# Duplicating the key tile by DMA instead of ScalarE, and re-spacing the output projection and shift steps across heads

A Trainium2 kernel in raw Bass, reviewed for correctness before it was run.

## The reference

~~~python
import numpy as np
import jax
import jax.numpy as jnp
def _softmax(x, axis=-1):
    return jax.nn.softmax(x, axis=axis)
def _gelu(x):
    return jax.nn.gelu(x, approximate=True)
def _silu(x):
    return jax.nn.silu(x)
def _sigmoid(x):
    return jax.nn.sigmoid(x)
def _layernorm(x, axis=-1, eps=1e-5):
    m = jnp.mean(x, axis=axis, keepdims=True)
    v = jnp.var(x, axis=axis, keepdims=True)
    return (x - m) / jnp.sqrt(v + eps)
def _scatter_add(tgt, idx, src, axis=0):
    return tgt.at[idx].add(src)
def _segment_sum(src, seg, n):
    return jax.ops.segment_sum(src, seg, n)
kernel_name = 'mk_conv_seq_d2_conv_nchw512_606141'
def setup_inputs(seed: int = 0):
    np.random.seed(seed)
    _w = jnp.asarray
    def _rec_inputs():
        import jax
        import jax.numpy as jnp
        _gk = jax.random.key(seed)
        x = 7.22e-05 + 1 * jax.random.normal(jax.random.fold_in(_gk, 1), (16, 512, 32, 32), jnp.float32)
        return x
    x = _rec_inputs()
    def _L0_conv_setup():
        import jax, jax.numpy as jnp
        import numpy as np
        N_HEADS = 8
        D_K = 64
        SCALE = D_K ** (-0.5)
        key = jax.random.key(seed)
        k1, k2, k3, k4, k5 = jax.random.split(key, 5)
        C = 512
        inner = N_HEADS * D_K
        return {'x': jax.random.normal(k1, (16, C, 32, 32), dtype=jnp.float32), 'W_qkv': jax.random.normal(k2, (C, 3 * inner), dtype=jnp.float32) * C ** (-0.5), 'b_qkv': jax.random.normal(k3, (3 * inner,), dtype=jnp.float32) * 0.02, 'W_out': jax.random.normal(k4, (inner, C), dtype=jnp.float32) * inner ** (-0.5), 'b_out': jax.random.normal(k5, (C,), dtype=jnp.float32) * 0.02}
    _L0_conv_all = _L0_conv_setup()
    _L0_conv_in = {k: v for k, v in _L0_conv_all.items() if k in ('W_qkv', 'b_qkv', 'W_out', 'b_out', )}
    del _L0_conv_all
    def _L1_conv_setup():
        import jax, jax.numpy as jnp
        import numpy as np
        BN_EPS = 1e-05
        def relu6(v):
            return jnp.clip(v, 0.0, 6.0)
        key = jax.random.key(seed)
        ks = jax.random.split(key, 7)
        C, R = (512, 128)
        B, H, W = (8, 128, 128)
        x = jax.random.normal(ks[0], (B, C, H, W), dtype=jnp.float32)
        w_guide = jax.random.normal(ks[1], (R, C), dtype=jnp.float32) * (1.0 / np.sqrt(C))
        w_fuse = jax.random.normal(ks[2], (C, R), dtype=jnp.float32) * (1.0 / np.sqrt(R))
        bn_gamma = jax.random.normal(ks[3], (C,), dtype=jnp.float32) * 0.1 + 1.0
        bn_beta = jax.random.normal(ks[4], (C,), dtype=jnp.float32) * 0.1
        bn_mean = jax.random.normal(ks[5], (C,), dtype=jnp.float32) * 0.1
        bn_var = jax.random.uniform(ks[6], (C,), dtype=jnp.float32, minval=0.5, maxval=1.5)
        return {'x': x, 'w_guide': w_guide, 'w_fuse': w_fuse, 'bn_gamma': bn_gamma, 'bn_beta': bn_beta, 'bn_mean': bn_mean, 'bn_var': bn_var}
    _L1_conv_all = _L1_conv_setup()
    _L1_conv_in = {k: v for k, v in _L1_conv_all.items() if k in ('w_guide', 'w_fuse', 'bn_gamma', 'bn_beta', 'bn_mean', 'bn_var', )}
    del _L1_conv_all
    return {
        "x": x,
        "L0_conv_W_qkv": _L0_conv_in["W_qkv"],
        "L0_conv_b_qkv": _L0_conv_in["b_qkv"],
        "L0_conv_W_out": _L0_conv_in["W_out"],
        "L0_conv_b_out": _L0_conv_in["b_out"],
        "L1_conv_w_guide": _L1_conv_in["w_guide"],
        "L1_conv_w_fuse": _L1_conv_in["w_fuse"],
        "L1_conv_bn_gamma": _L1_conv_in["bn_gamma"],
        "L1_conv_bn_beta": _L1_conv_in["bn_beta"],
        "L1_conv_bn_mean": _L1_conv_in["bn_mean"],
        "L1_conv_bn_var": _L1_conv_in["bn_var"],
    }
def reference(x, L0_conv_W_qkv, L0_conv_b_qkv, L0_conv_W_out, L0_conv_b_out, L1_conv_w_guide, L1_conv_w_fuse, L1_conv_bn_gamma, L1_conv_bn_beta, L1_conv_bn_mean, L1_conv_bn_var):
    import jax
    import jax.numpy as jnp
    def _L0_conv_ref(x, W_qkv, b_qkv, W_out, b_out):
        import jax, jax.numpy as jnp
        import numpy as np
        N_HEADS = 8
        D_K = 64
        SCALE = D_K ** (-0.5)
        B, C, H, W = x.shape
        N = H * W
        xt = x.reshape(B, C, N).transpose(0, 2, 1)
        qkv = (xt @ W_qkv + b_qkv).reshape(B, N, N_HEADS, 3 * D_K)
        q, k, v = jnp.split(qkv, 3, axis=-1)
        attn = jnp.einsum('bihd,bjhd->bhij', q, k) * SCALE
        attn = jax.nn.softmax(attn, axis=-1)
        res = jnp.einsum('bhij,bjhd->bihd', attn, v).reshape(B, N, N_HEADS * D_K)
        res = res @ W_out + b_out + xt
        return res.transpose(0, 2, 1).reshape(B, C, H, W)
    def _L1_conv_ref(x, w_guide, w_fuse, bn_gamma, bn_beta, bn_mean, bn_var):
        import jax, jax.numpy as jnp
        import numpy as np
        BN_EPS = 1e-05
        def relu6(v):
            return jnp.clip(v, 0.0, 6.0)
        y = jnp.mean(x, axis=(2, 3))
        y = relu6(jnp.einsum('rc,bc->br', w_guide, y))
        y = jnp.einsum('cr,br->bc', w_fuse, y)
        inv_std = jax.lax.rsqrt(bn_var + BN_EPS)
        y = relu6((y - bn_mean) * inv_std * bn_gamma + bn_beta)
        return x + y[:, :, None, None]
    def _gn(v, G=32, eps=1e-5):
        B_, C_, H_, W_ = v.shape
        g = v.reshape(B_, G, C_ // G, H_, W_)
        m = jnp.mean(g, axis=(2, 3, 4), keepdims=True)
        s = jnp.var(g, axis=(2, 3, 4), keepdims=True)
        return ((g - m) / jnp.sqrt(s + eps)).reshape(v.shape)
    def _ln_c(v, eps=1e-6):
        m = jnp.mean(v, axis=1, keepdims=True)
        s = jnp.var(v, axis=1, keepdims=True)
        return (v - m) / jnp.sqrt(s + eps)
    def _ln_t(v, eps=1e-5):
        m = jnp.mean(v, axis=-1, keepdims=True)
        s = jnp.var(v, axis=-1, keepdims=True)
        return (v - m) / jnp.sqrt(s + eps)
    def _to_tokens(v):
        B_, C_, H_, W_ = v.shape
        return v.reshape(B_, C_, H_ * W_).transpose(0, 2, 1)
    def _from_tokens(t, like):
        B_, C_, H_, W_ = like.shape
        return t.transpose(0, 2, 1).reshape(B_, C_, H_, W_)
    x = _L0_conv_ref(x, L0_conv_W_qkv, L0_conv_b_qkv, L0_conv_W_out, L0_conv_b_out)
    x = _L1_conv_ref(x, L1_conv_w_guide, L1_conv_w_fuse, L1_conv_bn_gamma, L1_conv_bn_beta, L1_conv_bn_mean, L1_conv_bn_var)
    return x
_drawn_inputs = setup_inputs
def setup_inputs(seed=0):
    import zlib
    import numpy as np
    out = dict(_drawn_inputs(seed))
    spreads = {}
    factors = {'L1_conv_bn_gamma': 7.99, 'L1_conv_bn_var': 4.537}
    for name, (base, spread) in spreads.items():
        noise = np.random.default_rng([zlib.crc32(name.encode()), seed]).standard_normal(out[name].shape)
        drawn = base * np.exp(spread * noise) if base else spread * noise
        out[name] = jnp.asarray(drawn.astype(out[name].dtype))
    for name, factor in factors.items():
        out[name] = (out[name] * factor).astype(out[name].dtype)
    return out
~~~

## The kernel before

This version passed the check below.

Parts that the change does not touch are left out, as marked.

~~~python
from contextlib import ExitStack
import concourse.bass as bass
from concourse import mybir
P = 128
F32 = mybir.dt.float32
F32R = mybir.dt.float32r
ALU = mybir.AluOpType
ACT = mybir.ActivationFunctionType
AX_X = mybir.AxisListType.X
BATCH, C, TOK = 16, 512, 1024
HEADS, DK, RED = 8, 64, 128
CK = C // P
HALF = TOK // 2
KT = TOK // P
PAIRS = HEADS // 2
UNITS = 2 * KT
STEPS = HEADS * UNITS
QKV = 3 * DK
VW = DK + 1
LAG = 3
SCORE_BANKS, HI_BUFS, LO_BUFS, RAW_BUFS = 3, 4, 3, 3
SCALE = DK ** -0.5
BN_EPS = 1e-5
QK_AT = {0: 0, 3: 1}
MAX_ORDER = [(4 * half + qt, kh) for half in range(2) for kh in range(2) for qt in range(4)]
MAX_FROM = 3
MAX_LATE = MAX_FROM + len(MAX_ORDER) - UNITS
SHIFT1_AT, SHIFT0_AT = 4, 12
OUT_AT = {6: (0, 0), 7: (0, 1), 8: (0, 2), 9: (0, 3), 12: (1, 0), 13: (1, 1), 14: (1, 2), 15: (1, 3)}
POOL_LO = (4, 7, 10, 13)
DEN_AT, RCP_AT, NORM_AT, RES_AT = (11, 3), (13, 5), (0, 8), (1, 9)
X_AT = {6: (5, 8, 11, 14), 7: (1, 4, 7, 10)}
SEAM = [("qk", 0), ("v", 0), ("qk", 1), ("v", 1), ("out", 0, 0), ("v", 2), ("max", 0), ("out", 0, 1), ("max", 1),
        ("v", 3), ("max", 2), ("out", 0, 2), ("max", 3), ("out", 0, 3), ("v", 4), ("max", 4), ("max", 5),
        ("out", 1, 0), ("v", 5), ("max", 6), ("out", 1, 1), ("max", 7), ("out", 1, 2), ("v", 6), ("out", 1, 3),
        ("max", 8), ("max", 9), ("gate1",), ("max", 10), ("max", 11), ("gate2",), ("shift",), ("v", 7), ("max", 12)]
def seam(ends, begins):
    return [i for i in SEAM if (ends if i[0] in ("out", "gate1", "gate2") else begins)]
def beside(h, u):
    items = []
    if u in QK_AT and h + 1 < HEADS:
        items.append(("qk", h + 1, QK_AT[u]))
    if u == SHIFT1_AT:
        items.append(("shift", h, 1))
    if u in OUT_AT and h % 2 == 0 and h > 0:
        items.append(("out", h // 2 - 1, *OUT_AT[u]))
    if u < MAX_LATE:
        items.append(("max", h, u + UNITS - MAX_FROM))
    if u >= MAX_FROM and h + 1 < HEADS:
        items.append(("max", h + 1, u - MAX_FROM))
    if u == SHIFT0_AT and h + 1 < HEADS:
        items.append(("shift", h + 1, 0))
    return items
def lo_done(g):
    pool = g % UNITS in POOL_LO
    return pool, sum((i % UNITS in POOL_LO) == pool for i in range(g + 1))
LO_POOL = HEADS * len(POOL_LO)
LO_DVE = STEPS - LO_POOL
def attention_block_kernel(nc, x, w_qkv, b_qkv, w_out, b_out, w_guide, w_fuse, gamma, beta, mean, var, out):
    x_v = x.rearrange("b (k p) h w -> b p k (h w)", p=P)
    out_v = out.rearrange("b (k p) h w -> b p k (h w)", p=P)
    wq_v = w_qkv.rearrange("(k p) n -> p k n", p=P)
    with ExitStack() as ctx:
        def sb(name, shape, dt=F32):
            return ctx.enter_context(nc.sbuf_tensor(name, shape, dt))
        def sem(name):
            return ctx.enter_context(nc.semaphore(name))
        wqkv_hi = sb("wqkv_hi", [P, CK, 3 * C], F32R)
        wqkv_lo = sb("wqkv_lo", [P, CK, 3 * C], F32R)
        wout_hi = sb("wout_hi", [P, PAIRS, C], F32R)
        wout_lo = sb("wout_lo", [P, PAIRS, C], F32R)
        x_hi = sb("x_hi", [P, CK, TOK], F32R)
        x_lo = sb("x_lo", [P, CK, TOK], F32R)
        x_raw = sb("x_raw", [P, HALF])
        v_hi = sb("v_hi", [P, KT, HEADS * VW], F32R)
        v_lo = sb("v_lo", [P, KT, HEADS * VW], F32R)
        q_both = sb("q_both", [P, 2, TOK], F32R)
        k_twice = sb("k_twice", [P, 2, TOK], F32R)
        k_low = sb("k_low", [P, 2, TOK], F32R)
        q_shift = sb("q_shift", [P, 2, HALF], F32R)
# ... lines 81 to 95 left out
        fuse_t = sb("fuse_t", [P, C])
        b_qk = sb("b_qk", [P, HEADS])
        b_v = sb("b_v", [P, PAIRS])
        b_res = sb("b_res", [P, CK])
# ... lines 100 to 107 left out
        rcp_dram = nc.dram_tensor("rcp_dram", [2, HALF], F32, kind="Internal").ap()
        ps_s = ctx.enter_context(nc.psum_tensor("ps_s", [P, SCORE_BANKS, HALF], F32))
        ps_o = ctx.enter_context(nc.psum_tensor("ps_o", [P, 2, HALF], F32))
        ps_m = ctx.enter_context(nc.psum_tensor("ps_m", [P, 2, HALF], F32))
        ps_p = ctx.enter_context(nc.psum_tensor("ps_p", [P, HALF], F32))
# ... lines 113 to 133 left out
        pv_ps = sem("pv_ps")
        out_ps = sem("out_ps")
        gate1_ps = sem("gate1_ps")
        gate2_ps = sem("gate2_ps")
        qk_hi_done = sem("qk_hi_done")
        v_hi_done = sem("v_hi_done")
        top_row_done = sem("top_row_done")
        p_hi_done = sem("p_hi_done")
        p_raw_done = sem("p_raw_done")
        den_done = sem("den_done")
        res_hi_done = sem("res_hi_done")
        y_done = sem("y_done")
        qk_lo_done = sem("qk_lo_done")
        v_lo_done = sem("v_lo_done")
        max_done = sem("max_done")
        top_done = sem("top_done")
        p_lo_dve = sem("p_lo_dve")
        rcp_done = sem("rcp_done")
        norm_done = sem("norm_done")
        out_done = sem("out_done")
        avg_done = sem("avg_done")
        y1_done = sem("y1_done")
        y2_done = sem("y2_done")
        gate_chain = sem("gate_chain")
        p_lo_pool = sem("p_lo_pool")
        res_lo_done = sem("res_lo_done")
        shift_in = [sem("shift_in0"), sem("shift_in1")]
        den_spread = sem("den_spread")
        rcp_out = sem("rcp_out")
        rcp_in = sem("rcp_in")
        stored = sem("stored")
        half_cols = [slice(0, HALF), slice(HALF, TOK)]
        def rows(h):
            return slice(DK * (h % 2), DK * (h % 2) + DK)
        def last(n, m=1):
            return lambda b, i: b * (n * m) + (i + 1) * m
        n_qk = n_shift = n_head_half = last(2 * HEADS)
        n_pair_half = last(2 * PAIRS)
        n_v = last(KT)
        n_max = last(HEADS * 2 * KT)
        n_top = last(2 * HEADS)
        n_step = last(STEPS)
        n_out = last(PAIRS * 2 * CK)
        n_one = last(1)
        n_x = last(2 * CK)
        n_x_dma = last(2 * CK, 16)
        n_shift_dma = last(HEADS, 32)
        n_head_half_dma = last(2 * HEADS, 16)
        out_i = lambda p, half, m: (p * 2 + half) * CK + m
        block = ctx.enter_context(nc.Block())
        @block.sync
        def _(sp):
            flat = acc[:].rearrange("p k n -> p (k n)")
            def load_first_x(j):
                if j:
                    sp.wait_ge(x_lo_done, j)
                sp.dma_start(x_raw[:, :], x_v[0][:, j // 2, half_cols[j % 2]]).then_inc(x_loaded, 16)
            for part in range(2):
                if part:
# ... lines 193 to 196 left out
                if part == 0:
                    sp.dma_start(bn[:, 0, :], gamma.rearrange("(k p) -> p k", p=P),
                                 allow_slow_non_contiguous=True).then_inc(vec_loaded, 16)
                    sp.dma_start(bn[:, 1, :], beta.rearrange("(k p) -> p k", p=P),
                                 allow_slow_non_contiguous=True).then_inc(vec_loaded, 16)
                    sp.dma_start(bn[:, 2, :], mean.rearrange("(k p) -> p k", p=P),
                                 allow_slow_non_contiguous=True).then_inc(vec_loaded, 16)
                    sp.dma_start(bn[:, 3, :], var.rearrange("(k p) -> p k", p=P),
                                 allow_slow_non_contiguous=True).then_inc(vec_loaded, 16)
                    sp.dma_start(tmp[:, 3, :], b_out.rearrange("(k p) -> p k", p=P),
                                 allow_slow_non_contiguous=True).then_inc(vec_loaded, 16)
                    sp.dma_start(b_qk[:, :], b_qkv.rearrange("(h j) -> j h", j=QKV)[0:P, :],
                                 allow_slow_non_contiguous=True).then_inc(vec_loaded, 16)
                    by_pair = b_qkv.rearrange("(q t j) -> t j q", t=2, j=QKV)
                    for t in range(2):
                        sp.dma_start(b_v[rows(t), :], by_pair[t, P:QKV, :],
                                 allow_slow_non_contiguous=True).then_inc(vec_loaded, 16)
            sp.wait_ge(w_lo_done, 2)
            sp.dma_start(flat[:, 0:PAIRS * C].rearrange("p (q n) -> p q n", q=PAIRS),
                         w_out.rearrange("(q p) n -> p q n", p=P)).then_inc(w_loaded, 16)
            sp.dma_start(flat[:, 2048:2560], w_guide).then_inc(w_loaded, 16)
            sp.dma_start(flat[:, 2560:3072].rearrange("p (k r) -> p k r", k=CK),
                         w_fuse.rearrange("(k p) r -> p k r", p=P)).then_inc(w_loaded, 16)
            def load_x(b, j):
                sp.wait_ge(x_lo_done, n_x(b, j - 1) if j else n_x(b - 1, 2 * CK - 1))
                sp.dma_start(x_raw[:, :], x_v[b][:, j // 2, half_cols[j % 2]]).then_inc(x_loaded, 16)
            def shift_operand(b, h, half):
                sp.wait_ge(top_row_done, n_shift(b, 2 * h + half))
                sp.dma_start(q_shift[0:DK, half, :].bitcast(F32),
                             q_both[0:DK, h % 2, half_cols[half]].bitcast(F32)).then_inc(shift_in[half], 16)
                sp.dma_start(q_shift[DK:DK + 1, half, :].bitcast(F32),
                             top_row[:, half, :].bitcast(F32)).then_inc(shift_in[half], 16)
            def spread_den(b, h, half):
                i = 2 * h + half
                sp.wait_ge(den_done, n_head_half(b, i))
                row = 0 if h % 2 == 0 else 31
                sp.dma_start(den_sp[:, :], den_rows[row:row + 1, :]).then_inc(den_spread, 16)
            def spread_rcp(b, h, half):
                i = 2 * h + half
                sp.wait_ge(rcp_done, n_head_half(b, i))
                sp.dma_start(rcp_dram[half].rearrange("(p a) -> p a", p=P), rcp_sp[:, :]).then_inc(rcp_out, 16)
                sp.wait_ge(rcp_out, n_head_half_dma(b, i))
                sp.dma_start(res[rows(h), half, :], rcp_dram[half].partition_broadcast(DK)).then_inc(rcp_in, 16)
            def attention(b, has_next):
                chunk = 0
                for h in range(HEADS):
                    for u in range(UNITS):
                        for item in beside(h, u):
                            if item[0] == "shift":
                                shift_operand(b, item[1], item[2])
                        if u == DEN_AT[0]:
                            spread_den(b, h, 0)
                        if u == DEN_AT[1] and h:
                            spread_den(b, h - 1, 1)
                        if u == RCP_AT[0]:
                            spread_rcp(b, h, 0)
                        if u == RCP_AT[1] and h:
                            spread_rcp(b, h - 1, 1)
                        if has_next and (h + (u + 2) // UNITS) in X_AT and (u + 2) % UNITS in X_AT[h + (u + 2) // UNITS]:
                            load_x(b + 1, chunk)
                            chunk += 1
            def end(b, has_next, items):
                spread_den(b, HEADS - 1, 1)
                spread_rcp(b, HEADS - 1, 1)
                for item in items:
                    if item[0] == "shift":
                        shift_operand(b + 1, 0, 0)
                for m in range(CK):
                    sp.wait_ge(y_done, b * CK + m + 1)
                    sp.dma_start(out_v[b][:, m, :], acc[:, m, :]).then_inc(stored, 16)
                sp.wait_ge(stored, b * (CK * 16) + CK * 16)
                if has_next:
                    sp.dma_start(acc[:, :, :], x_v[b + 1]).then_inc(acc_loaded, 16)
            for j in range(2, 2 * CK):
                load_first_x(j)
            sp.wait_ge(w_lo_done, 3)
            sp.wait_ge(tr_ps, 2)
            sp.wait_ge(b_ps, 1)
            sp.dma_start(acc[:, :, :], x_v[0]).then_inc(acc_loaded, 16)
            shift_operand(0, 0, 0)
            with sp.Fori(0, BATCH - 1) as b:
                attention(b, True)
                end(b, True, seam(True, True))
            attention(BATCH - 1, False)
            end(BATCH - 1, False, seam(True, False))
        @block.gpsimd
        def _(pool):
            nc.gpsimd.memset(ident[:, :], 0.0).then_inc(consts_done, 1)
            nc.gpsimd.memset(v_hi[:, :, :].bitcast(F32), 1.0).then_inc(consts_done, 1)
            nc.gpsimd.memset(v_lo[:, :, :].bitcast(F32), 0.0).then_inc(consts_done, 1)
            pool.wait_ge(consts_done, 3)
            nc.gpsimd.memset(k_low[DK:P, :, :].bitcast(F32), 1.0).then_inc(consts_done, 1)
            pool.wait_ge(consts_done, 4)
            nc.gpsimd.affine_select(out=ident[:, :], in_=ident[:, :], compare_op=ALU.not_equal, fill=1.0,
                                    base=0, pattern=[[-1, P]], channel_multiplier=1).then_inc(consts_done, 1)
            def split_x(b, j):
                pool.wait_ge(x_hi_done, n_x(b, j))
                cols = (slice(None), j // 2, half_cols[j % 2])
                nc.gpsimd.tensor_tensor(out=x_lo[cols], in0=x_raw[:, :], in1=x_hi[cols].bitcast(F32),
                                        op=ALU.subtract).then_inc(x_lo_done, 1)
            def split_res(b, p, half):
                pool.wait_ge(res_hi_done, n_pair_half(b, 2 * p + half))
                nc.gpsimd.tensor_tensor(out=res_lo[:, half_cols[half]], in0=res[:, half, :],
                                        in1=res_hi[:, half_cols[half]].bitcast(F32),
                                        op=ALU.subtract).then_inc(res_lo_done, 1)
            def attention(b, has_next):
                chunk = 0
                for g in range(STEPS):
                    h, u = divmod(g, UNITS)
                    if lo_done(g)[0]:
# ... lines 307 to 309 left out
                        nc.gpsimd.tensor_tensor(out=p_lo[:, g % LO_BUFS, :], in0=p_raw[:, g % RAW_BUFS, :],
                                                in1=p_hi[:, g % HI_BUFS, :].bitcast(F32),
                                                op=ALU.subtract).then_inc(p_lo_pool, 1)
                    if h and h % 2 == 0 and u in RES_AT:
                        split_res(b, h // 2 - 1, RES_AT.index(u))
                    if has_next and h in X_AT and u in X_AT[h]:
                        split_x(b + 1, chunk)
                        chunk += 1
            def end(b):
                split_res(b, PAIRS - 1, 0)
                split_res(b, PAIRS - 1, 1)
            for j in range(2 * CK):
                split_x(0, j)
            with pool.Fori(0, BATCH - 1) as b:
                attention(b, True)
                end(b)
            attention(BATCH - 1, False)
            end(BATCH - 1)
        @block.scalar
        def _(act):
            flat = acc[:].rearrange("p k n -> p (k n)")
            act.wait_ge(std_in, 1)
            nc.scalar.activation(tmp[:, 1, :], tmp[:, 0, :], ACT.Sqrt).then_inc(std_done, 1)
            def split_x(b, j):
                act.wait_ge(x_loaded, n_x_dma(b, j))
                nc.scalar.activation(x_hi[:, j // 2, half_cols[j % 2]], x_raw[:, :],
                                     ACT.Copy).then_inc(x_hi_done, 1)
            def qk(b, h, half):
                act.wait_ge(qk_ps, n_qk(b, 2 * h + half))
                cols = (h % 2, half_cols[half])
                nc.scalar.activation(q_both[(slice(0, DK), *cols)], ps_p[0:DK, :], ACT.Identity,
                                     bias=b_qk[0:DK, h:h + 1])
                nc.scalar.activation(k_twice[(slice(DK, P), *cols)], ps_p[DK:P, :], ACT.Identity,
                                     bias=b_qk[DK:P, h:h + 1])
                nc.scalar.activation(k_twice[(slice(0, DK), *cols)], ps_p[DK:P, :], ACT.Identity,
                                     bias=b_qk[DK:P, h:h + 1]).then_inc(qk_hi_done, 1)
            def v(b, kt):
                act.wait_ge(v_ps, n_v(b, kt))
                nc.scalar.activation(v_hi[:, kt, :].rearrange("p (h j) -> p h j", j=VW)[:, :, 0:DK],
                                     ps_s[:, kt % SCORE_BANKS, :].rearrange("p (h j) -> p h j", j=DK),
                                     ACT.Copy).then_inc(v_hi_done, 1)
            def shift(b, h, half):
                act.wait_ge(shift_ps, n_shift(b, 2 * h + half))
                if h:
                    act.wait_ge(shift_in[half], n_shift_dma(b, h - 1))
                nc.scalar.activation(top_row[:, half, :], ps_p[0:4, 0:P], ACT.Copy,
                                     scale=-1.0).then_inc(top_row_done, 1)
            def den(b, h, half):
                i = 2 * h + half
                act.wait_ge(pv_ps, n_step(b, h * UNITS + half * KT + KT - 1))
                if i:
                    act.wait_ge(den_spread, n_head_half_dma(b, i - 1))
                at = DK if h % 2 == 0 else DK - 32
                nc.scalar.activation(den_rows[:, :], ps_o[at:at + 32, half, :], ACT.Copy).then_inc(den_done, 1)
            def split_res(b, p, half):
                act.wait_ge(norm_done, n_head_half(b, 2 * (2 * p + 1) + half))
                if p:
                    act.wait_ge(out_ps, n_out(b, out_i(p - 1, half, CK - 1)))
                nc.scalar.activation(res_hi[:, half_cols[half]], res[:, half, :],
                                     ACT.Copy).then_inc(res_hi_done, 1)
            def attention(b, has_next):
                chunk = 0
                for g in range(STEPS):
# ... lines 373 to 386 left out
                    for item in beside(h, u):
                        if item[0] == "qk":
                            qk(b, item[1], item[2])
                        if item[0] == "shift":
                            shift(b, item[1], item[2])
                    if u == DEN_AT[0]:
                        den(b, h, 0)
                    if u == DEN_AT[1] and h:
                        den(b, h - 1, 1)
                    if u in RES_AT and h and h % 2 == 0:
                        split_res(b, h // 2 - 1, RES_AT.index(u))
                    if has_next and h in X_AT and u in X_AT[h]:
                        if chunk == 0:
                            act.wait_ge(qk_ps, n_qk(b, 2 * HEADS - 1))
                        split_x(b + 1, chunk)
                        chunk += 1
            def between(b, nb, items):
                for item in items:
                    if item[0] == "qk":
                        qk(nb, 0, item[1])
                    if item[0] == "v":
                        v(nb, item[1])
# ... lines 409 to 414 left out
            def gate(b):
                act.wait_ge(y2_done, n_one(b, 0))
                for m in range(CK):
                    nc.scalar.activation(acc[:, m, :], acc[:, m, :], ACT.Identity,
                                         bias=y2[:, 3, m:m + 1]).then_inc(y_done, 1)
            for part in range(2):
                act.wait_ge(w_loaded, 16 * (part + 1))
# ... lines 422 to 432 left out
            with act.Fori(0, BATCH - 1) as b:
                attention(b, True)
                den(b, HEADS - 1, 1)
                between(b, b + 1, seam(True, True))
                gate(b)
            attention(BATCH - 1, False)
            den(BATCH - 1, HEADS - 1, 1)
            between(BATCH - 1, BATCH, seam(True, False))
            gate(BATCH - 1)
        @block.vector
        def _(dve):
# ... lines 444 to 473 left out
            dve.wait_ge(b_ps, 1)
            nc.vector.tensor_tensor(out=b_res[:, :], in0=ps_p[:, 0:CK], in1=tmp[:, 3, :],
                                    op=ALU.add).then_inc(b_done, 1)
            def qk(b, h, half):
                dve.wait_ge(qk_hi_done, n_qk(b, 2 * h + half))
                cols = (h % 2, half_cols[half])
                nc.vector.scalar_tensor_tensor(out=q_both[(slice(DK, P), *cols)], in0=ps_p[0:DK, :],
                                               scalar=b_qk[0:DK, h:h + 1],
                                               in1=q_both[(slice(0, DK), *cols)].bitcast(F32),
                                               op0=ALU.add, op1=ALU.subtract)
                nc.vector.scalar_tensor_tensor(out=k_low[(slice(0, DK), *cols)], in0=ps_p[DK:P, :],
                                               scalar=b_qk[DK:P, h:h + 1],
                                               in1=k_twice[(slice(DK, P), *cols)].bitcast(F32),
                                               op0=ALU.add, op1=ALU.subtract).then_inc(qk_lo_done, 1)
            def v(b, kt):
                dve.wait_ge(v_hi_done, n_v(b, kt))
                cols = [t[:, kt, :].rearrange("p (h j) -> p h j", j=VW)[:, :, 0:DK] for t in (v_lo, v_hi)]
                nc.vector.tensor_tensor(out=cols[0],
                                        in0=ps_s[:, kt % SCORE_BANKS, :].rearrange("p (h j) -> p h j", j=DK),
                                        in1=cols[1].bitcast(F32), op=ALU.subtract).then_inc(v_lo_done, 1)
            def row_max(b, h, i):
                qt, kh = MAX_ORDER[i]
# ... lines 496 to 504 left out
            def out_add(b, p, half, m):
# ... lines 506 to 509 left out
                else:
                    dve.wait_ge(out_done, n_out(b, i - 2 * CK))
                to = acc[:, m, half_cols[half]]
                if p < PAIRS - 1:
                    nc.vector.tensor_tensor(out=to, in0=ps_p[:, :], in1=to, op=ALU.add).then_inc(out_done, 1)
                else:
                    nc.vector.scalar_tensor_tensor(out=to, in0=ps_p[:, :], scalar=1.0, in1=to, op0=ALU.mult,
                                                   op1=ALU.add, accum_out=sums[:, m, half:half + 1]).then_inc(out_done, 1)
            def reciprocal(b, h, half):
                dve.wait_ge(den_spread, n_head_half_dma(b, 2 * h + half))
                nc.vector.reciprocal(rcp_sp[:, :], den_sp[:, :]).then_inc(rcp_done, 1)
            def normalise(b, h, half):
                dve.wait_ge(rcp_in, n_head_half_dma(b, 2 * h + half))
                nc.vector.tensor_tensor(out=res[rows(h), half, :], in0=ps_o[rows(h), half, :],
                                        in1=res[rows(h), half, :], op=ALU.mult).then_inc(norm_done, 1)
# ... lines 525 to 533 left out
            def attention(b):
                for g in range(STEPS):
                    h, u = divmod(g, UNITS)
                    if g:
                        p_low(b, g - 1)
                    if u - 1 in QK_AT and h + 1 < HEADS:
                        qk(b, h + 1, QK_AT[u - 1])
                    for item in beside(h, u):
                        if item[0] == "max":
# ... lines 543 to 545 left out
                    if u == RCP_AT[0]:
                        reciprocal(b, h, 0)
                    if u == RCP_AT[1] and h:
                        reciprocal(b, h - 1, 1)
                    if u in NORM_AT and h:
                        normalise(b, h - 1, NORM_AT.index(u))
                p_low(b, STEPS - 1)
            gate_links = 5
            def between(b, nb, items):
                links = [0]
                def chain(ins):
                    links[0] += 1
                    ins.then_inc(gate_chain, 1)
                    dve.wait_ge(gate_chain, b * gate_links + links[0])
                if ("out", 0, 0) in items:
                    normalise(b, HEADS - 1, 0)
                for item in items:
                    if item[0] == "qk":
                        qk(nb, 0, item[1])
                    if item[0] == "v":
                        v(nb, item[1])
                    if item[0] == "max":
                        row_max(nb, 0, item[1])
                    if item == ("out", 0, 0):
                        reciprocal(b, HEADS - 1, 1)
                    if item == ("out", 0, 3):
                        normalise(b, HEADS - 1, 1)
                    if item[0] == "out":
                        out_add(b, PAIRS - 1, item[1], item[2])
# ... lines 575 to 579 left out
                    if item[0] == "gate1":
                        dve.wait_ge(gate1_ps, n_one(b, 0))
                        nc.vector.tensor_scalar(y1[:, :], ps_p[:, 0:1], 0.0, 6.0, ALU.max, ALU.min).then_inc(y1_done, 1)
                    if item[0] == "gate2":
                        dve.wait_ge(gate2_ps, n_one(b, 0))
                        chain(nc.vector.tensor_tensor(out=y2[:, 1, :], in0=ps_p[:, 0:CK], in1=bn_scale[:, :], op=ALU.mult))
                        chain(nc.vector.tensor_tensor(out=y2[:, 2, :], in0=y2[:, 1, :], in1=bn_shift[:, :], op=ALU.add))
                        chain(nc.vector.tensor_scalar(y2[:, 1, :], y2[:, 2, :], 0.0, 6.0, ALU.max, ALU.min))
# ... lines 588 to 597 left out
        def _(pe):
            flat = acc[:].rearrange("p k n -> p (k n)")
            mm = nc.tensor.matmul
            pe.wait_ge(consts_done, 5)
            pe.wait_ge(w_loaded, 16 * 5)
            pe.wait_ge(vec_loaded, 16 * 8)
            for k in range(CK):
                done = nc.tensor.transpose(ps_m[:, 0, k * P:(k + 1) * P], flat[:, 2048 + k * P:2048 + (k + 1) * P], ident[:, :])
# ... lines 606 to 609 left out
            for m in range(CK):
                for q in range(PAIRS):
                    done = mm(ps_p[:, m:m + 1], flat[:, q * C + m * P:q * C + (m + 1) * P], b_v[:, q:q + 1],
                              start=(q == 0), stop=(q == PAIRS - 1))
            done.then_inc(b_ps, 1)
            def split3(to, pairs):
                n = 3 * len(pairs)
                i = 0
                for a_hi, a_lo, b_hi, b_lo in pairs:
                    for a, c in ((a_hi, b_hi), (a_hi, b_lo), (a_lo, b_hi)):
                        done = mm(to, a, c, start=(i == 0), stop=(i == n - 1))
                        i += 1
                return done
            def qk(b, h, half, free):
                free()
                if h == 0:
                    pe.wait_ge(x_lo_done, n_x(b, 2 * CK - 1))
                w, t = slice(h * QKV, h * QKV + P), half_cols[half]
                split3(ps_p[:, :], [(wqkv_hi[:, k, w], wqkv_lo[:, k, w], x_hi[:, k, t], x_lo[:, k, t])
                                    for k in range(CK)]).then_inc(qk_ps, 1)
            def v(b, kt):
                if kt >= SCORE_BANKS:
                    pe.wait_ge(v_lo_done, n_v(b, kt - SCORE_BANKS))
                t = slice(kt * P, (kt + 1) * P)
                w_v = [w[:, :, :].rearrange("p k (h j) -> p k h j", j=QKV)[:, :, :, P:QKV] for w in (wqkv_hi, wqkv_lo)]
                split3(ps_s[:, kt % SCORE_BANKS, :], [(x_hi[:, k, t], x_lo[:, k, t], w_v[0][:, k], w_v[1][:, k])
                                                      for k in range(CK)]).then_inc(v_ps, 1)
            def row_max(b, h, i):
                qt, kh = MAX_ORDER[i]
                if i in (0, 4):
                    pe.wait_ge(qk_lo_done, n_qk(b, 2 * h + i // 4))
                if h or i >= 2:
                    pe.wait_ge(max_done, n_max(b, h * 2 * KT + i - 2))
                mm(ps_m[:, i % 2, :], q_both[:, h % 2, qt * P:(qt + 1) * P],
                   k_twice[:, h % 2, half_cols[kh]], start=True, stop=True).then_inc(max_ps, 1)
            def shift(b, h, half, free):
                free()
                pe.wait_ge(top_done, n_top(b, 2 * h + half))
                nc.tensor.transpose(ps_p[0:4, 0:P], top[:, h % 2, 4 * half:4 * half + 4],
                                    ident[:, :]).then_inc(shift_ps, 1)
            def out_proj(b, p, half, m, free):
                free()
                pe.wait_ge(res_lo_done, n_pair_half(b, 2 * p + half))
                w, t = slice(m * P, (m + 1) * P), half_cols[half]
                split3(ps_p[:, :], [(wout_hi[:, p, w], wout_lo[:, p, w], res_hi[:, t], res_lo[:, t])]).then_inc(out_ps, 1)
            def scores(b, g):
                h, u = divmod(g, UNITS)
                half, kt = divmod(u, KT)
                if g >= SCORE_BANKS:
                    pe.wait_ge(p_raw_done, n_step(b, g - SCORE_BANKS))
                else:
                    pe.wait_ge(v_lo_done, n_v(b, KT - 1))
                if kt == 0:
                    pe.wait_ge(shift_in[half], n_shift_dma(b, h))
                keys = slice(kt * P, (kt + 1) * P)
                to = ps_s[:, g % SCORE_BANKS, :]
                mm(to, k_twice[:, h % 2, keys], q_both[:, h % 2, half_cols[half]], start=True, stop=False)
                mm(to, k_low[0:DK + 1, h % 2, keys], q_shift[0:DK + 1, half, :],
                   start=False, stop=True).then_inc(score_ps, 1)
            def values(b, g):
                h, u = divmod(g, UNITS)
                half, kt = divmod(u, KT)
                if kt == 0 and h:
                    pe.wait_ge(norm_done, n_head_half(b, 2 * (h - 1) + half))
                at = h * VW if h % 2 == 0 else h * VW - DK
                cols = slice(at, at + P)
                to = ps_o[:, half, :]
                pe.wait_ge(p_hi_done, n_step(b, g))
                mm(to, v_hi[:, kt, cols], p_hi[:, g % HI_BUFS, :], start=(kt == 0), stop=False)
                mm(to, v_lo[:, kt, cols], p_hi[:, g % HI_BUFS, :], start=False, stop=False)
                by_pool, n = lo_done(g)
                if by_pool:
                    pe.wait_ge(p_lo_pool, b * LO_POOL + n)
                else:
                    pe.wait_ge(p_lo_dve, b * LO_DVE + n)
                mm(to, v_hi[:, kt, cols], p_lo[:, g % LO_BUFS, :], start=False, stop=(kt == KT - 1)).then_inc(pv_ps, 1)
            reader = [None]
            def free():
                if reader[0]:
                    pe.wait_ge(*reader[0])
            def shared(item, b):
                kind = item[0]
                if kind == "qk":
                    qk(b, item[1], item[2], free)
                    reader[0] = (qk_lo_done, n_qk(b, 2 * item[1] + item[2]))
                if kind == "shift":
                    shift(b, item[1], item[2], free)
# ... lines 697 to 700 left out
            def attention(b):
                reader[0] = (top_row_done, n_shift(b, 0))
                for g in range(STEPS + LAG):
# ... lines 704 to 707 left out
                    if g < STEPS:
                        for item in beside(*divmod(g, UNITS)):
                            if item[0] == "max":
                                row_max(b, item[1], item[2])
                            else:
                                shared(item, b)
            def between(b, nb, items):
                for item in items:
                    if item[0] == "qk":
                        shared(("qk", 0, item[1]), nb)
                    if item[0] == "v":
                        v(nb, item[1])
# ... lines 720 to 725 left out
                    if item[0] == "gate1":
                        free()
                        pe.wait_ge(avg_done, n_one(b, 0))
                        for k in range(CK):
                            done = mm(ps_p[:, 0:1], guide_t[:, k, :], avg[:, k:k + 1], start=(k == 0), stop=(k == CK - 1))
                        done.then_inc(gate1_ps, 1)
                        reader[0] = (y1_done, n_one(b, 0))
                    if item[0] == "gate2":
                        free()
                        for m in range(CK):
                            done = mm(ps_p[:, m:m + 1], fuse_t[:, m * P:(m + 1) * P], y1[:, :], start=True, stop=True)
                        done.then_inc(gate2_ps, 1)
                        reader[0] = (y2_done, n_one(b, 0))
            pe.wait_ge(w_lo_done, 3)
            pe.wait_ge(tr_done, 2)
            reader[0] = (b_done, 1)
            between(0, 0, seam(False, True))
            with pe.Fori(0, BATCH - 1) as b:
                attention(b)
                between(b, b + 1, seam(True, True))
            attention(BATCH - 1)
            between(BATCH - 1, BATCH, seam(True, False))
_INS = ["x", "L0_conv_W_qkv", "L0_conv_b_qkv", "L0_conv_W_out", "L0_conv_b_out", "L1_conv_w_guide", "L1_conv_w_fuse",
        "L1_conv_bn_gamma", "L1_conv_bn_beta", "L1_conv_bn_mean", "L1_conv_bn_var"]
_OUTS = [((16, 512, 32, 32), "float32")]
def kernel(**inputs):
# ... lines 752 to 757 left out
    for name in _INS:
        a = _np.ascontiguousarray(inputs[name])
        arrays[f"in_{name}_dram"] = a
        args.append(nc.dram_tensor(f"in_{name}_dram", a.shape, _mybir.dt.from_np(a.dtype), kind="ExternalInput").ap())
    for i, (shape, dtype) in enumerate(_OUTS):
        dt = _mybir.dt.from_np(_np.dtype(dtype))
        args.append(nc.dram_tensor(f"out_{i}_dram", shape, dt, kind="ExternalOutput").ap())
# ... lines 765 to 768 left out
~~~

## The change

The version takes one of the three PSUM evacuations per query/key half off ScalarE. ScalarE writes keys to the upper 64 partitions of `k_twice`, and a sync-queue DMA (`twice`) copies them to the lower 64, with PE waiting on a new semaphore `k_in` before the row-max matmuls. The four output-projection steps per half are spread over an even and an odd head instead of packing eight into every second head. The second-half shift moves from step 5 to step 6 of the head (`SHIFT1_AT` 4 to 5), and the seam order on the sync queue is adjusted to suit.

~~~diff
--- before.py
+++ after.py
@@ -24,10 +24,10 @@
 QK_AT = {0: 0, 3: 1}
 MAX_ORDER = [(4 * half + qt, kh) for half in range(2) for kh in range(2) for qt in range(4)]
 MAX_FROM = 3
 MAX_LATE = MAX_FROM + len(MAX_ORDER) - UNITS
-SHIFT1_AT, SHIFT0_AT = 4, 12
-OUT_AT = {6: (0, 0), 7: (0, 1), 8: (0, 2), 9: (0, 3), 12: (1, 0), 13: (1, 1), 14: (1, 2), 15: (1, 3)}
+SHIFT1_AT, SHIFT0_AT = 5, 12
+OUT_AT = {7: 0, 9: 1, 11: 2, 14: 3}
 POOL_LO = (4, 7, 10, 13)
 DEN_AT, RCP_AT, NORM_AT, RES_AT = (11, 3), (13, 5), (0, 8), (1, 9)
 X_AT = {6: (5, 8, 11, 14), 7: (1, 4, 7, 10)}
 SEAM = [("qk", 0), ("v", 0), ("qk", 1), ("v", 1), ("out", 0, 0), ("v", 2), ("max", 0), ("out", 0, 1), ("max", 1),
@@ -41,10 +41,10 @@
     if u in QK_AT and h + 1 < HEADS:
         items.append(("qk", h + 1, QK_AT[u]))
     if u == SHIFT1_AT:
         items.append(("shift", h, 1))
-    if u in OUT_AT and h % 2 == 0 and h > 0:
-        items.append(("out", h // 2 - 1, *OUT_AT[u]))
+    if u in OUT_AT and h > 1:
+        items.append(("out", h // 2 - 1, h % 2, OUT_AT[u]))
     if u < MAX_LATE:
         items.append(("max", h, u + UNITS - MAX_FROM))
     if u >= MAX_FROM and h + 1 < HEADS:
         items.append(("max", h + 1, u - MAX_FROM))
@@ -156,8 +156,9 @@
         y2_done = sem("y2_done")
         gate_chain = sem("gate_chain")
         p_lo_pool = sem("p_lo_pool")
         res_lo_done = sem("res_lo_done")
+        k_in = sem("k_in")
         shift_in = [sem("shift_in0"), sem("shift_in1")]
         den_spread = sem("den_spread")
         rcp_out = sem("rcp_out")
         rcp_in = sem("rcp_in")
@@ -219,8 +220,13 @@
                          w_fuse.rearrange("(k p) r -> p k r", p=P)).then_inc(w_loaded, 16)
             def load_x(b, j):
                 sp.wait_ge(x_lo_done, n_x(b, j - 1) if j else n_x(b - 1, 2 * CK - 1))
                 sp.dma_start(x_raw[:, :], x_v[b][:, j // 2, half_cols[j % 2]]).then_inc(x_loaded, 16)
+            def twice(b, h, half):
+                sp.wait_ge(qk_hi_done, n_qk(b, 2 * h + half))
+                cols = (h % 2, half_cols[half])
+                sp.dma_start(k_twice[(slice(0, DK), *cols)].bitcast(F32),
+                             k_twice[(slice(DK, P), *cols)].bitcast(F32)).then_inc(k_in, 16)
             def shift_operand(b, h, half):
                 sp.wait_ge(top_row_done, n_shift(b, 2 * h + half))
                 sp.dma_start(q_shift[0:DK, half, :].bitcast(F32),
                              q_both[0:DK, h % 2, half_cols[half]].bitcast(F32)).then_inc(shift_in[half], 16)
@@ -243,8 +249,10 @@
                     for u in range(UNITS):
                         for item in beside(h, u):
                             if item[0] == "shift":
                                 shift_operand(b, item[1], item[2])
+                            if item[0] == "qk":
+                                twice(b, item[1], item[2])
                         if u == DEN_AT[0]:
                             spread_den(b, h, 0)
                         if u == DEN_AT[1] and h:
                             spread_den(b, h - 1, 1)
@@ -256,10 +264,13 @@
                             load_x(b + 1, chunk)
                             chunk += 1
             def end(b, has_next, items):
                 spread_den(b, HEADS - 1, 1)
-                spread_rcp(b, HEADS - 1, 1)
                 for item in items:
+                    if item[0] == "qk":
+                        twice(b + 1, 0, item[1])
+                    if item == ("out", 0, 0):
+                        spread_rcp(b, HEADS - 1, 1)
                     if item[0] == "shift":
                         shift_operand(b + 1, 0, 0)
                 for m in range(CK):
                     sp.wait_ge(y_done, b * CK + m + 1)
@@ -272,8 +283,10 @@
             sp.wait_ge(w_lo_done, 3)
             sp.wait_ge(tr_ps, 2)
             sp.wait_ge(b_ps, 1)
             sp.dma_start(acc[:, :, :], x_v[0]).then_inc(acc_loaded, 16)
+            for half in range(2):
+                twice(0, 0, half)
             shift_operand(0, 0, 0)
             with sp.Fori(0, BATCH - 1) as b:
                 attention(b, True)
                 end(b, True, seam(True, True))
@@ -339,10 +352,8 @@
                 cols = (h % 2, half_cols[half])
                 nc.scalar.activation(q_both[(slice(0, DK), *cols)], ps_p[0:DK, :], ACT.Identity,
                                      bias=b_qk[0:DK, h:h + 1])
                 nc.scalar.activation(k_twice[(slice(DK, P), *cols)], ps_p[DK:P, :], ACT.Identity,
-                                     bias=b_qk[DK:P, h:h + 1])
-                nc.scalar.activation(k_twice[(slice(0, DK), *cols)], ps_p[DK:P, :], ACT.Identity,
                                      bias=b_qk[DK:P, h:h + 1]).then_inc(qk_hi_done, 1)
             def v(b, kt):
                 act.wait_ge(v_ps, n_v(b, kt))
                 nc.scalar.activation(v_hi[:, kt, :].rearrange("p (h j) -> p h j", j=VW)[:, :, 0:DK],
@@ -637,8 +648,9 @@
             def row_max(b, h, i):
                 qt, kh = MAX_ORDER[i]
                 if i in (0, 4):
                     pe.wait_ge(qk_lo_done, n_qk(b, 2 * h + i // 4))
+                    pe.wait_ge(k_in, n_head_half_dma(b, 2 * h + i // 4))
                 if h or i >= 2:
                     pe.wait_ge(max_done, n_max(b, h * 2 * KT + i - 2))
                 mm(ps_m[:, i % 2, :], q_both[:, h % 2, qt * P:(qt + 1) * P],
                    k_twice[:, h % 2, half_cols[kh]], start=True, stop=True).then_inc(max_ps, 1)
~~~

## The check

The check is the build for the chip, then a run in the instruction-level simulator with its race detector on. The run must end, and the outputs must be finite and agree with the reference within bounds. The ways it can end:

A. it passes
B. a data race: two accesses to the same memory (SBUF, PSUM or DRAM) that nothing orders, a PSUM bank conflict among them
C. a semaphore race: a wait that different increments can meet, or an increment or clear that is not ordered with a wait and can change what the wait sees
D. deadlock or hang: instructions wait on each other for ever, whether the build finds the cycle, the simulator stops, or the run times out
E. NaN or inf turns up in an output or on the way
F. wrong values: finite, but they differ from the reference by more than the check allows
G. a read of memory that was never written or still holds another tile's data, or an access out of bounds
H. the build refuses the kernel: no space, an operand or instruction that the hardware rules do not allow, or a check of the builder such as low-precision accumulation
I. the chip stops the program with an error

## The review, before the run

**`k_in` (least trusted).** Both halves of a head increment this one semaphore, by 16 per DMA. PE waits for the intermediate value: `pe.wait_ge(k_in, n_head_half_dma(b, 2 * h + i // 4))`. For b=0, h=0 that is 16 at i=0 and 32 at i=4. The totals agree: 16 DMAs per batch add 256, and each batch's base is `b*256`.

The question is whether the half-0 copy must land before the half-1 copy is issued.
- SP never waits on `k_in`. Before the second copy it waits only for `qk_hi_done`.
- That comes from ACT, which waits `qk_ps`, which comes from PE's `qk(h+1, 1)`. PE's `free()` there waits for `qk_lo_done` of half 0, a DVE event unrelated to the DMA.
- The only `k_in` wait that could close the gap is in `row_max(h+1, 0)`. At u=3 `beside` appends `("qk", h+1, 1)` before `("max", h+1, 0)`. In `SEAM`, `("qk", 1)` likewise precedes `("max", 0)`. The prologue has the same order.

Both copies may therefore be in flight on one semaphore. The wait for 16 can be met by part of each, for example 10 + 6. The Trainium skill's DMA page says completion is not FIFO per issuing engine and asks for one semaphore per in-flight slot. PE could then read lower `k_twice` columns that are still stale. Several steps separate the copies in time, so values would probably be right in a run, but no instruction orders them.

The older DMA semaphores shown avoid this.
- `shift_in` is split by half, and its pair of DMAs is awaited only at 32.
- `stored` is awaited only at the full batch total.
- `rcp_in` of one half is consumed by `normalise` before the next `reciprocal` lets SP issue again.

From one head to the next `k_in` is safe: `row_max(h, 4)` waits for both halves before PE reaches `qk(h+1, 0)`.

**`k_twice` contents.** The DMA write is ordered after PE's reads two heads back through `qk_ps`, ACT, `qk_hi_done` and SP. ACT's next overwrite of the DMA source follows PE's i=4 wait. `scores` adds no wait, but follows that same wait in PE order. DVE only reads the upper half. The F32 bitcast on both sides copies already rounded bits, as `shift_operand` does. Shapes are 64 by 512 on both sides.

**`res`, with half 1 now projected in the odd head.** `spread_rcp(2, 1)` overwrites `res` half 1 at h=3, u=5, before PE waits `res_lo_done` for that half at u=7. The old PE wait therefore no longer orders Pool's read. Another chain does. Pool's `split_res` at h=2, u=9 precedes its `p_lo` at u=10. PE's `values` waits for that through `p_lo_pool`, and `den(2, 1)` follows the later `pv_ps`. ACT's own read precedes its `den`. Closed.

**`res_hi`/`res_lo` reuse.** `split_res(p, 1)` waits `out_ps` for `out_i(p-1, 1, CK-1)`. For p=1 that is produced at h=3, u=14 and needed at h=4, u=9. Safe.

**Output counts.** h=2..7 gives pairs 0 to 2, both halves, m=0..3 in `out_i` order. Pair 3 stays in the seam. That is 32 per batch, as `n_out` expects.

**`ps_p`.** `free()` serialises qk, shift and out generically. The new spacing puts no two users at one step.

**Deadlock.** SP meets `twice` at u=0 and u=3, ahead of PE's waits at u=3 and u=7. At u=5 `shift_operand` precedes `spread_rcp`, and needs only PE and ACT at u=5. In `end`, the two `twice` calls precede `spread_rcp`, matching DVE, which does both qk items before `reciprocal`. The last batch still has `("out", 0, 0)`, so its `spread_rcp` is issued.

**Uninitialised reads, numerics, build.** Each lower `k_twice` half has a copy counted before use, apart from the `k_in` ambiguity. The arithmetic is unchanged, and nothing larger is allocated beyond one semaphore.

A 19%, B 7%, C 66%, D 3%, E 1%, F 1%, G 1%, H 1%, I 1%.

Forecast: C

## The result

The version failed with a semaphore race.

~~~text
SemaphoreRace: SP (I-89) increments semaphore 147:k_in from 16 to 32 and is not ordered after PE (I-5549)'s wait for it >= 16, which can be met by SP (I-87) (incremented it to 16) and also by this update: on hardware the wait may pass after either.
~~~

## The repair

A later version passed the same check. Against the failing version:

~~~diff
--- before.py
+++ after.py
@@ -151,19 +151,19 @@
         rcp_done = sem("rcp_done")
         norm_done = sem("norm_done")
         out_done = sem("out_done")
         avg_done = sem("avg_done")
         y1_done = sem("y1_done")
         y2_done = sem("y2_done")
         gate_chain = sem("gate_chain")
         p_lo_pool = sem("p_lo_pool")
         res_lo_done = sem("res_lo_done")
-        k_in = sem("k_in")
+        k_in = [sem("k_in0"), sem("k_in1")]
         shift_in = [sem("shift_in0"), sem("shift_in1")]
         den_spread = sem("den_spread")
         rcp_out = sem("rcp_out")
         rcp_in = sem("rcp_in")
         stored = sem("stored")
         half_cols = [slice(0, HALF), slice(HALF, TOK)]
         def rows(h):
             return slice(DK * (h % 2), DK * (h % 2) + DK)
         def last(n, m=1):
@@ -173,18 +173,19 @@
         n_v = last(KT)
         n_max = last(HEADS * 2 * KT)
         n_top = last(2 * HEADS)
         n_step = last(STEPS)
         n_out = last(PAIRS * 2 * CK)
         n_one = last(1)
         n_x = last(2 * CK)
         n_x_dma = last(2 * CK, 16)
         n_shift_dma = last(HEADS, 32)
+        n_head_dma = last(HEADS, 16)
         n_head_half_dma = last(2 * HEADS, 16)
         out_i = lambda p, half, m: (p * 2 + half) * CK + m
         block = ctx.enter_context(nc.Block())
         @block.sync
         def _(sp):
             flat = acc[:].rearrange("p k n -> p (k n)")
             def load_first_x(j):
                 if j:
                     sp.wait_ge(x_lo_done, j)
@@ -219,19 +220,19 @@
             sp.dma_start(flat[:, 2560:3072].rearrange("p (k r) -> p k r", k=CK),
                          w_fuse.rearrange("(k p) r -> p k r", p=P)).then_inc(w_loaded, 16)
             def load_x(b, j):
                 sp.wait_ge(x_lo_done, n_x(b, j - 1) if j else n_x(b - 1, 2 * CK - 1))
                 sp.dma_start(x_raw[:, :], x_v[b][:, j // 2, half_cols[j % 2]]).then_inc(x_loaded, 16)
             def twice(b, h, half):
                 sp.wait_ge(qk_hi_done, n_qk(b, 2 * h + half))
                 cols = (h % 2, half_cols[half])
                 sp.dma_start(k_twice[(slice(0, DK), *cols)].bitcast(F32),
-                             k_twice[(slice(DK, P), *cols)].bitcast(F32)).then_inc(k_in, 16)
+                             k_twice[(slice(DK, P), *cols)].bitcast(F32)).then_inc(k_in[half], 16)
             def shift_operand(b, h, half):
                 sp.wait_ge(top_row_done, n_shift(b, 2 * h + half))
                 sp.dma_start(q_shift[0:DK, half, :].bitcast(F32),
                              q_both[0:DK, h % 2, half_cols[half]].bitcast(F32)).then_inc(shift_in[half], 16)
                 sp.dma_start(q_shift[DK:DK + 1, half, :].bitcast(F32),
                              top_row[:, half, :].bitcast(F32)).then_inc(shift_in[half], 16)
             def spread_den(b, h, half):
                 i = 2 * h + half
                 sp.wait_ge(den_done, n_head_half(b, i))
@@ -643,19 +644,19 @@
                     pe.wait_ge(v_lo_done, n_v(b, kt - SCORE_BANKS))
                 t = slice(kt * P, (kt + 1) * P)
                 w_v = [w[:, :, :].rearrange("p k (h j) -> p k h j", j=QKV)[:, :, :, P:QKV] for w in (wqkv_hi, wqkv_lo)]
                 split3(ps_s[:, kt % SCORE_BANKS, :], [(x_hi[:, k, t], x_lo[:, k, t], w_v[0][:, k], w_v[1][:, k])
                                                       for k in range(CK)]).then_inc(v_ps, 1)
             def row_max(b, h, i):
                 qt, kh = MAX_ORDER[i]
                 if i in (0, 4):
                     pe.wait_ge(qk_lo_done, n_qk(b, 2 * h + i // 4))
-                    pe.wait_ge(k_in, n_head_half_dma(b, 2 * h + i // 4))
+                    pe.wait_ge(k_in[i // 4], n_head_dma(b, h))
                 if h or i >= 2:
                     pe.wait_ge(max_done, n_max(b, h * 2 * KT + i - 2))
                 mm(ps_m[:, i % 2, :], q_both[:, h % 2, qt * P:(qt + 1) * P],
                    k_twice[:, h % 2, half_cols[kh]], start=True, stop=True).then_inc(max_ps, 1)
             def shift(b, h, half, free):
                 free()
                 pe.wait_ge(top_done, n_top(b, 2 * h + half))
                 nc.tensor.transpose(ps_p[0:4, 0:P], top[:, h % 2, 4 * half:4 * half + 4],
                                     ident[:, :]).then_inc(shift_ps, 1)
~~~

## Which parts matter

Each of these was run through the same check:

- only the part of the repair at lines 182 to 182 (from `n_head_half_dma = last(2 * HEADS, 16)`) of the failing version: failed with a semaphore race, as before

## Why

**The fault.** Both copies of a head increment one semaphore. In `twice`, the DMA ends with `.then_inc(k_in, 16)` for half 0 and for half 1. PE waits for the value between them: `pe.wait_ge(k_in, n_head_half_dma(b, 2 * h + i // 4))`. For b=0, h=0 that is 16 at i=0 and 32 at i=4.

**The message, counted out.** `k_in` only grows, so the step to 16 and the step from 16 to 32 are its first two increments. Both come from the prologue loop `for half in range(2): twice(0, 0, half)`, so I-87 is the half-0 copy and I-89 the half-1 copy. A wait for 16 is `n_head_half_dma(0, 0)`. It occurs once, at `row_max(0, 0, 0)` in `between(0, 0, seam(False, True))`; the next head already needs 48. That wait is I-5549.

**Why nothing orders them.**
- The one wait inside `twice`, and SP's only wait between the two copies, is `sp.wait_ge(qk_hi_done, n_qk(b, 2 * h + half))`, so 1 and then 2.
- `qk_hi_done` reaches 2 once ACT has evacuated PE's second qk.
- In `SEAM`, `("qk", 1)` stands before `("max", 0)`. PE therefore issues the second qk before it reaches the wait for 16.
- PE's `free()` at the second qk waits for `qk_lo_done`, which DVE raises without looking at the copy.

The half-1 copy can thus be issued before PE has passed its wait and before the half-0 copy is complete. Sixteen can then be made of increments from both copies, which is the tool's complaint. The same order holds in every later head: head 0 of a later batch follows `SEAM` again, and for the other heads `beside` puts `("qk", h + 1, 1)` before `("max", h + 1, 0)` at u=3. The run reports only the first case.

**The repair.** Three edits work together.
- `k_in` becomes a list of two semaphores.
- The DMA increments `k_in[half]`.
- PE waits on `k_in[i // 4]` for `n_head_dma(b, h)`.

Each semaphore now gets 16 per head, so the count must be per head. `n_head_dma = last(HEADS, 16)` supplies it: 128 per batch instead of 256.

Each semaphore also has at most one copy outstanding against a wait. Its next increment comes from `twice(h + 1, half)`, which follows PE's qk of head h+1. PE reaches that qk at head h, u=0 for half 0 and u=3 for half 1, or in the seam for the next batch. Its i=0 and i=4 waits for head h were passed at head h-1, u=3 and u=7, or in the previous seam.

This cures the race: only the awaited copy can raise that semaphore to the awaited value.

**What the runs decide.** The `n_head_dma` line alone failed as before. It defines a name that the failing version never uses. It is needed only because the new wait calls it. The other three edits were not run separately. The re-spaced `OUT_AT`, `SHIFT1_AT` and the moved `spread_rcp` are unchanged in the version that passed, so they are not the cause.

**Not settled.** No run shows whether the simulated data would have been wrong. That the later heads race too is read from the code.

## On a chip

It is a real hazard on a chip: the Trainium skill's DMA page reports that two in-flight DMAs sharing one semaphore were seen on trn2 to pass such a wait with some partitions still stale. By the code, the exposed reads are the row-max matmuls i=0 to 3, because PE's i=4 wait covers both copies before `scores` reads `k_twice`. How often it would happen here, and how far a wrong row maximum would reach the output, is not shown.

## The review in hindsight

The review named the right letter and the right place. The deciding step was to ask what SP waits for before the second copy, not only whether the totals agree. It followed `qk_hi_done` back through ACT to PE and found that `free()` waits on "a DVE event unrelated to the DMA". It then used the item order, `("qk", 1)` before `("max", 0)`, to show that the one wait that could close the gap comes too late.

Its comparison with `shift_in` was also useful. That semaphore is split by half and awaited only at multiples of 32, after both DMAs of its pair, which is close to the shape of the repair. It also remarked that the step from one head to the next is safe, because `row_max(h, 4)` waits first. The same order, with `row_max(h, 0)` waiting for half 0 and `row_max(h, 4)` for half 1 before PE reaches the next head's qk, is what makes two semaphores enough in the repair.

It could have narrowed the harm: only the first four row-max matmuls of a head read under the ambiguous wait.

## What to carry to other kernels

When a copy moves from a compute engine to a DMA, look at each wait for an intermediate value of its semaphore. Check that the issuing engine cannot start the next DMA on that semaphore until the wait has passed or the copies it counts are complete. Matching totals do not show this; trace what the issuing engine waits for back to the waiting engine, and compare its place there with the place of the wait. Where two transfers can be in flight and an intermediate value is awaited, give each its own semaphore and recount the wait values, as this repair did, and make the same check again for the next DMA on each new semaphore.
